# A change to a kernel

A Trainium2 kernel in raw Bass. Each change is traced through the code before it is run; then its result is given, and at the end why.

## The inputs

The reference program's inputs, by name, type and shape:

~~~text
L0_attn_x: float32 [2, 1024, 128]
L0_attn_miu_x: float32 [1, 1, 128]
L0_attn_lambda_: float32 [5, 1, 1, 128]
L0_attn_A_lora: float32 [128, 160]
L0_attn_B_lora: float32 [5, 32, 128]
L0_attn_td_miu: float32 [1, 1, 128]
L0_attn_td_A: float32 [128, 64]
L0_attn_td_B: float32 [64, 128]
L0_attn_u: float32 [2, 64]
L0_attn_Wr: float32 [128, 128]
L0_attn_Wk: float32 [128, 128]
L0_attn_Wv: float32 [128, 128]
L0_attn_Wg: float32 [128, 128]
L0_attn_Wo: float32 [128, 128]
L0_attn_gn_gamma: float32 [128]
L0_attn_gn_beta: float32 [128]
L0_ffn_router_w: float32 [128, 16]
L0_ffn_w1: float32 [16, 128, 256]
L0_ffn_b1: float32 [16, 256]
L0_ffn_w2: float32 [16, 256, 128]
L0_ffn_b2: float32 [16, 128]
L0_c: float32 [2, 128]
L0_wmod: float32 [128, 768]
L1_attn_Wq: float32 [128, 512]
L1_attn_Wk: float32 [128, 512]
L1_attn_Wv: float32 [128, 512]
L1_attn_Wo: float32 [512, 128]
L1_ffn_gate_w: float32 [8, 128]
L1_ffn_w1: float32 [8, 128, 704]
L1_ffn_w2: float32 [8, 704, 128]
L1_ffn_w3: float32 [8, 128, 704]
L1_c: float32 [2, 128]
L1_wmod: float32 [128, 768]
~~~

## The kernel

This version passes the check below. Parts that the changes do not touch are left out, as marked.

~~~python
from contextlib import ExitStack
import numpy as np
import concourse.bass as bass
from concourse import mybir
F32 = mybir.dt.float32
I32 = mybir.dt.int32
U32 = mybir.dt.uint32
ALU = mybir.AluOpType
ACT = mybir.ActivationFunctionType
AX = mybir.AxisListType
P = 128
BATCH, SEQ, C = 2, 1024, 128
CHUNKS = SEQ // P
TILES = BATCH * CHUNKS
LN_EPS = 1e-5
RW_HEADS, RW_DIM = 2, 64
LORA = 32
MIXES = 5
TD_RANK = 64
LEAF = 32
# ... lines 21 to 27 left out
BATCHES = ((0, 4), (4, 6), (6, 7), (7, 8))
W0 = 2 * F0 + 3
PAY0 = C
# ... lines 31 to 36 stand in the diff
TAIL1 = F1 - FULL1 * P
T1 = 256
ROUTED1 = CHUNKS - 1
# ... lines 40 to 51 left out
def shape_constants():
    i = np.arange(P)
    row, col = i[:, None], i[None, :]
    parts = {}
    parts["ident"] = (row == col)
# ... lines 57 to 66 stand in the diff
        leaf.append((s // (2 * m) == t // (2 * m)) & (s % (2 * m) < m) & (t % (2 * m) >= m))
    parts["leaf"] = np.concatenate(leaf, axis=1)
    parts["iota16"] = np.broadcast_to(np.arange(E0), (P, E0))
    parts["iota15"] = np.broadcast_to(np.arange(EXTRA0), (P, EXTRA0))
    parts["first16"] = np.broadcast_to(P * np.arange(E0), (P, E0))
    parts["full16"] = parts["first16"] + P
    parts["to_over16"] = OVER0 - parts["full16"]
    parts["iota_tile"] = np.broadcast_to(np.concatenate([np.arange(WIDE1), np.arange(NARROW1)]), (P, TABLE1))
    parts["pair"] = 2 * (row + SEQ * np.repeat(np.arange(BATCH), 2) - P) + np.tile(np.arange(2), BATCH)
    parts["base4"] = (row == 0) * CAP1 * np.arange(E1_LIVE)[None, :]
    parts["spare1"] = 2 * BATCH * SEQ + row + P * np.arange(2)[None, :]
    at, cols = {}, 0
    for name, a in parts.items():
        at[name] = (cols, cols + a.shape[1])
        cols += a.shape[1]
    return at, np.concatenate([np.asarray(a, np.float32) for a in parts.values()], axis=1)
CONST_AT, _ = shape_constants()
CONST_COLS = max(b for _, b in CONST_AT.values())
def bass_adaln_stack(nc, t, out):
    ctx = ExitStack()
    with ctx:
        def sb(name, shape, dt=F32):
            return ctx.enter_context(nc.sbuf_tensor(name, shape, dt))
        def sem(name):
            return ctx.enter_context(nc.semaphore(name))
        const = sb("const", [P, CONST_COLS])
        def cst(name):
            a, b = CONST_AT[name]
            return const[:, a:b]
# ... lines 96 to 101 left out
        quad = ctx.enter_context(nc.psum_tensor("quad", [P, 4, 512], F32))
        bank = [quad[:, i, :] for i in range(4)]
        bank.append(None)
        pair = ctx.enter_context(nc.psum_tensor("pair", [P, 1024], F32))
# ... lines 106 to 166 left out
def rwkv_phase(nc, t, const, x_sb, x_bc, eps_pow, mod_col, mod_row, bank, pair, cst, W0T, mv, rstd, W1, s_w1, s_w2,
               sbw_all, h_all, blank, s_fill, router, s_router, gate, s_gate1, wall, s_wall, mx, oh, idf, ends,
               slot, s_sent):
    with ExitStack() as ctx:
        def sb(name, shape, dt=F32):
            return ctx.enter_context(nc.sbuf_tensor(name, shape, dt))
        def sem(name):
            return nc.alloc_semaphore(name)
# ... lines 175 to 189 left out
        FIRST, NEXT, REST = (0, 1), (1, 4), (4, CHUNKS)
# ... lines 191 to 284 left out
        new = sb("r_new", [P, len(BATCHES), E0 + 1])
# ... lines 286 to 306 left out
        def _(sp):
# ... lines 308 to 338 left out
            sp.dma_start(staged[TAIL1:P, :, 2 * F1 + MAIN1:],
                         blank[TAIL1:P, 0:1, 0:C].to_broadcast([P - TAIL1, E1_LIVE, C])).then_inc(s_w2, 16)
            sp.dma_start(t["moe0_slots"][0:USED_ROWS, :].rearrange("(q p) n -> p q n", p=P),
                         blank[:, 0:1, 0:C].to_broadcast([P, USED_ROWS // P, C])).then_inc(s_slab, 16)
            sp.dma_start(wall[:, :, :], t["experts0"].rearrange("e p n -> p e n")).then_inc(s_wall, 16)
            slots = t["moe1_slots"].rearrange("(q k p) n -> k p q n", k=2, p=P)
            for k in range(2):
                sp.dma_start(slots[k], blank[:, k:k + 1, :].to_broadcast([P, SLOTS1 // T1, PAY])).then_inc(s_fill, 16)
# ... lines 347 to 360 left out
        def _(dve):
# ... lines 362 to 365 left out
            dve.memset(new[:, 0, 0:1], 0.0).then_inc(s_zero, 1)
# ... lines 367 to 381 left out
            def columns(layer):
                dve.wait_ge(s_cols, layer + 1)
                cols = bank[3][:, layer * 4:(layer + 1) * 4].rearrange("p (n b) -> p n b", n=2)
                for n in range(2):
                    dve.tensor_scalar(mod_col[:, layer, n, :], cols[:, n, :], float(n), None, ALU.add).then_inc(s_colv, 1)
# ... lines 387 to 400 left out
            def norm_rows_of(layer):
                dve.wait_ge(s_rows, 2 * layer + 2)
                srows = bank[4 + layer][:, :].rearrange("p (k b n) -> p k b n", k=2, b=BATCH)
                for k in range(2):
                    dve.tensor_scalar(sbw_all[:, layer, k], srows[:, k], float(k), None, ALU.add).then_inc(s_sbw, 1)
# ... lines 406 to 529 left out
                dve.tensor_tensor_scan(ends[:, k, :], cst("ones")[:, 0:E0 + 1], new[:, k, :], 0.0, ALU.mult,
                                       ALU.add).then_inc(s_place, 1)
# ... lines 532 to 635 left out
        def _(pool):
# ... lines 637 to 652 left out
            def shifts(c0, c1):
                done = 2 * ((FIRST, NEXT, REST).index((c0, c1)) - 1)
# ... lines 655 to 752 left out
        def _(act):
# ... lines 754 to 771 left out
            def norm(n):
                act.wait_ge(s_shift, 2 if n < NEXT[1] else 4)
                for b in range(BATCH):
                    c = n + b * CHUNKS
                    act.activation(xn[:, b, :], x_bc[:, b, n, :], ACT.Identity, bias=shift0[:, c:c + 1],
                                   scale=rstd[:, c:c + 1]).then_inc(s_xn, 1)
# ... lines 778 to 826 left out
            def step(i, q, prepare, tail):
# ... lines 828 to 852 left out
                if prepare:
                    act.wait_ge(s_ktT, i + 1)
                    act.activation(ktm[:, :, :], bank[4][:, 0:N].rearrange("p (b n) -> p b n", b=BATCH),
                                   ACT.Copy).then_inc(s_ktm, 1)
# ... lines 857 to 860 left out
                act.activation(att[0:64, :, 64:128], scores[0:64, :, 160:224], ACT.Copy).then_inc(s_off, 1)
                act.activation(att[0:32, :, 32:64], scores[0:32, :, 224:256], ACT.Copy).then_inc(s_off, 1)
                act.activation(att[64:96, :, 96:128], scores[64:96, :, 224:256], ACT.Copy).then_inc(s_off, 1)
# ... lines 864 to 873 left out
        def _(pe):
# ... lines 875 to 893 left out
            def lora(n):
                pe.wait_ge(s_xm, n + 1)
                pe.matmul(bank[1][:, 0:N], a_lora[:, 0:P], xm[:, :, :].rearrange(flat), start=True, stop=True)
                pe.matmul(bank[1][3 * LORA:4 * LORA, N:2 * N], a_lora[:, P:P + LORA], xm[:, :, :].rearrange(flat),
                          start=True, stop=True, tile_position=(0, 3 * LORA)).then_inc(s_lora, 1)
            def mix(n):
# ... lines 900 to 902 left out
                for f in range(4):
                    rows = slice(f * LORA, (f + 1) * LORA)
                    pe.matmul(mixed(f), b_pad[rows, f, :], lh[rows, :], start=True, stop=True,
                              tile_position=(f * LORA, 0))
                rows = slice(3 * LORA, 4 * LORA)
                pe.matmul(mixed(4), b_last[rows, :], lh4[rows, :], start=True, stop=True,
                          tile_position=(3 * LORA, 0)).then_inc(s_mix, 1)
# ... lines 910 to 947 left out
            def leaf_scores(slot, k_op, r_op):
                for u in range(4):
                    h, b = u // 2, u % 2
                    rows = slice(h * RW_DIM, (h + 1) * RW_DIM)
                    for k in range(4):
                        cols = slice(b * P + k * LEAF, b * P + (k + 1) * LEAF)
                        pe.matmul(pair[k * LEAF:(k + 1) * LEAF, u * 256 + slot * LEAF:u * 256 + (slot + 1) * LEAF],
                                  k_op[rows, cols], r_op[rows, cols], start=True, stop=True,
                                  tile_position=(h * RW_DIM, k * LEAF))
# ... lines 957 to 984 left out
            def first_rows(k):
                out, first, count, wide = blocks(k)
# ... lines 987 to 994 left out
            def ranks(k):
                out, first, count, wide = blocks(k)
# ... lines 997 to 1004 left out
            def step(i, q, prepare, tail):
# ... lines 1006 to 1055 left out
                for b in range(BATCH):
                    for h in range(RW_HEADS):
                        rows, at = slice(h * RW_DIM, (h + 1) * RW_DIM), (h * BATCH + b) * 256
                        last = pe.matmul(pair[0:64, at + 160:at + 224], kl[6][rows, b * P:b * P + 64],
                                         rl[6][rows, b * P + 64:b * P + 128], start=True, stop=True,
                                         tile_position=(h * RW_DIM, 0))
# ... lines 1062 to 1091 left out
                for b in range(BATCH):
                    for h in range(RW_HEADS):
                        cols = slice(h * RW_DIM, (h + 1) * RW_DIM)
                        last = pe.matmul(bank[5][cols, N + b * P + h * RW_DIM:N + b * P + (h + 1) * RW_DIM],
                                         ktm[:, b, cols], v_sb[:, b, cols], start=True, stop=True,
                                         tile_position=(0, h * RW_DIM), skip_group_check=True)
# ... lines 1098 to 1115 left out
def gather_results(pool, t, yt, slot, c, s_back):
    for b in range(BATCH):
        n = b * CHUNKS + c
        pool.indirect_dma_start(out=yt[:, n, :], out_offset=None, in_=t["moe0_slots"],
                                in_offset=bass.IndirectOffsetOnAxis(ap=slot[:, n:n + 1], axis=0)).then_inc(s_back[c], 16)
def expert_phase(nc, t, const, bank, cst, wall, s_wall, h_all, ends, s_sent, mx, gate,
                 gate_rows, s_gate, yt, weight, slot, s_back):
    with ExitStack() as ctx:
        def sb(name, shape, dt=F32):
            return ctx.enter_context(nc.sbuf_tensor(name, shape, dt))
        def sem(name):
            return nc.alloc_semaphore(name)
# ... lines 1128 to 1179 left out
        def _(act):
            act.wait_ge(s_grow, 1)
            act.activation(gate_rows[:, :, :], bank[6][:, 0:E1_LIVE * C].rearrange("p (e n) -> p e n", e=E1_LIVE),
                           ACT.Copy).then_inc(s_growc, 1)
            act.activation(weight[:, :], mx[:, :, 0], ACT.Exp, scale=-1.0).then_inc(s_exp, 1)
# ... lines 1185 to 1190 left out
        def _(dve):
            for k in range(len(BATCHES)):
                dve.tensor_tensor(le[:, :, k, :], ends[0:1, k, None, 1:].to_broadcast([1, EXTRA0, E0]),
                                  cst("iota15")[0:1, :, None].to_broadcast([1, EXTRA0, E0]), ALU.is_le).then_inc(s_step, 1)
# ... lines 1195 to 1262 left out
def layer1_phase(nc, t, const, x_sb, x_bc, eps_pow, sbw, mod_col, mod_row, quad, bank, pair, cst, hT_all, W, s_w1, s_w2,
                 s_fill, gate_rows, yt, weight, slot0, s_back, wall, h_all, out):
    with ExitStack() as ctx:
        def sb(name, shape, dt=F32):
            return ctx.enter_context(nc.sbuf_tensor(name, shape, dt))
        def sem(name):
            return nc.alloc_semaphore(name)
        PER = BATCH * GROUPS
        UNITS = CHUNKS * PER
        LAST = UNITS - PER
        D = HL_DIM
        H = range(HPG)
        J = range(GROUPS)
        qk = [sb(f"h_qk{k}", [P, 2, P]) for k in range(PER)]
# ... lines 1277 to 1287 stand in the diff
        s_zero, s_proj, s_qkv = sem("h_s_zero"), sem("h_s_proj"), sem("h_s_qkv")
        s_tok, s_kqt, s_ng, s_outc = sem("h_s_tok"), sem("h_s_kqt"), sem("h_s_ng"), sem("h_s_outc")
# ... lines 1290 to 1295 stand in the diff
        nmv = sb("g_mv", [P, BATCH, 2])
        nrstd = sb("g_rstd", [P, BATCH])
# ... lines 1298 to 1306 left out
        cum = sb("g_cum", [P, BATCH, E])
# ... lines 1308 to 1313 left out
        cnt_i = sb("g_cnt_i", [1, E], I32)
# ... lines 1315 to 1356 left out
        s_cnt, s_tab, s_table = sem("g_s_cnt"), sem("g_s_tab"), sem("g_s_table")
# ... lines 1358 to 1382 left out
        def unit(i, k, d):
            return i + (k + d) // PER, (k + d) % PER
        def live(i, k, d, last=UNITS):
            return not isinstance(i, int) or 0 <= i * PER + k + d < last
        def upto(n, most):
            return min(n, most) if isinstance(n, int) else n
        def filled(i, k):
            return upto(i * PER + k + 2, UNITS + 3)
        def steps(eng, step):
            step(0, -2)
            step(0, -1)
            for i in range(2):
                for k in range(PER):
                    step(i, k)
            for n in range(0, CHUNKS - 3):
                for k in range(PER):
                    step(n + 2, k)
            for k in range(PER + 3):
                step(CHUNKS - 1, k)
        USUAL = {"stats": 3, "normalise": 4, "logits": 5, "top2": 6, "rank": 7, "slots": PER}
        def routed(i, k, part):
            for m in (i - 2, i - 1, i):
                if 0 <= m < ROUTED1 and (i - 1 - m) * PER + k == USUAL[part]:
                    return m
# ... lines 1407 to 1412 stand in the diff
            return n * len(F) + f
        def halves(n):
# ... lines 1415 to 1422 left out
        def up_bank(n, f):
            return quad[:, block_of(n, f) % 4, :]
# ... lines 1425 to 1430 left out
        COUNT = (CHUNKS - 1, PER + 1)
        LATE = 3
        @block.tensor
        def _(pe):
# ... lines 1435 to 1442 left out
            pe.wait_ge(s_w1, 16 * 5)
            pe.sem_inc(s_qkv, 2)
# ... lines 1445 to 1453 stand in the diff
                b, j = q // GROUPS, q % GROUPS
                cols = slice(j * P, (j + 1) * P)
# ... lines 1456 to 1458 left out
                pe.wait_ge(s_qkv, (now + 3) * 2)
# ... lines 1460 to 1467 left out
            def token_major(i, k):
                now = i * PER + k
                pe.wait_ge(s_kqt, upto((now + 2) * 2, UNITS * 2 + 2))
                pe.wait_ge(s_ng, upto(now + 2, UNITS + 3))
                if k % GROUPS == 3 and live(i, k, -4):
                    pe.wait_ge(s_outc, i * BATCH + (k - 3) // GROUPS)
                last = None
                if live(i, k, 1):
                    q = unit(i, k, 1)[1]
                    pe.wait_ge(s_qkv, (now + 3) * 2)
                    pe.transpose(token[:, 0:P], qk[q][:, 1, :], cst("ident"))
# ... lines 1479 to 1489 stand in the diff
                if last is not None:
                    last.then_inc(s_tok, 1)
            def products(i, k):
                now = i * PER + k
                pe.wait_ge(s_mask, now + 2)
                last = None
# ... lines 1496 to 1536 stand in the diff
                pe.nop(nofuse=True)
# ... lines 1538 to 1574 stand in the diff
                if (i, k) == (CHUNKS - 1, PER + 1):
                    pe.wait_ge(s_mask, UNITS + 3)
                    up(0, 0)
                    up(0, 1)
                if (i, k) == (CHUNKS - 1, PER + 2):
                    up(0, 2)
                    up(0, 3)
                if live(i, k, 2):
                    project(i, k)
                if live(i, k, 1) or live(i, k, -1) or live(i, k, -3):
# ... lines 1585 to 1602 stand in the diff
                    pe.wait_ge(f_x[n % NB], n // NB * 16 + 16)
                else:
                    pe.wait_ge(r_h, CHUNKS * BATCH)
# ... lines 1606 to 1624 left out
            def down(n):
# ... lines 1626 to 1629 left out
                for k in range(halves(n)):
                    if n:
                        pe.wait_ge(f_y, before(n - 1) + min(k + 1, halves(n - 1)))
                    cols = slice(k * P, (k + 1) * P)
                    for f in range(FULL1):
                        pe.matmul(acc[k], hid[n % 2][:, f, cols], w[:, 2 * F1 + f * C:2 * F1 + (f + 1) * C],
                                  start=(f == 0), stop=False)
                    pe.matmul(acc[k], hid[n % 2][:, FULL1, cols], w[:, 2 * F1 + MAIN1:], start=False,
# ... lines 1638 to 1644 stand in the diff
                    up(n, 0)
                    up(n, 1)
                    down(n - 1)
# ... lines 1648 to 1655 left out
        def _(act):
            act.sem_inc(s_x, BATCH)
            def enter(c, b):
                act.wait_ge(p_turn, c * BATCH + b + 1)
                act.activation(hT_all[:, b * CHUNKS + c, :], entering(c, b), ACT.Identity, bias=mod_col[:, 1, 0, b:b + 1],
                               scale=mod_col[:, 1, 1, b:b + 1]).then_inc(p_hT, 1)
            for b in range(BATCH):
                enter(0, b)
            def step(i, k):
                now = i * PER + k
                if (i, k) == (CHUNKS - 1, PER):
                    turn(0)
                if (i, k) == (CHUNKS - 1, PER + 2):
                    act.activation(warm[:, :], cst("ones")[:, 0:1], ACT.Silu)
                    silu(0, 0)
                    silu(0, 1)
                if live(i, k, 2):
                    q = unit(i, k, 2)[1]
                    act.wait_ge(s_proj, now + 3)
                    act.activation(qk[q][:, :, :], proj[:, 0:2 * P].rearrange("p (k n) -> p k n", k=2),
                                   ACT.Copy).then_inc(s_qkv, 1)
                    act.activation(vt[q][:, :], proj[:, 2 * P:3 * P], ACT.Copy,
                                   scale=cst("decay_inv")[:, 0:1]).then_inc(s_qkv, 1)
                    if enters(i, k):
                        enter(*enters(i, k))
                if live(i, k, 1):
# ... lines 1682 to 1694 stand in the diff
                    act.wait_ge(s_tok, filled(i, k))
                    act.wait_ge(s_x, m * BATCH + (b + 1))
                    act.activation(added[b][:, :], token[:, 3 * P:4 * P], ACT.Copy,
                                   scale=cst("decay_out")[:, 0:1]).then_inc(s_outc, 1)
                if live(i, k, 0):
                    act.wait_ge(s_left, now + 1)
# ... lines 1701 to 1707 stand in the diff
                    weigh(m)
            def weigh(m):
                act.wait_ge(r_gap, m + 1)
                act.activation(eg[:, :], gap[:, :], ACT.Exp).then_inc(r_eg, 1)
            def turn(n):
                act.wait_ge(f_turn, n + 1)
                act.activation(x_of(n)[:, 0:halves(n) * P], turned[:, 0:halves(n) * P], ACT.Copy).then_inc(f_xT, 1)
# ... lines 1715 to 1733 left out
        def _(dve):
# ... lines 1735 to 1756 left out
            for k in range(PER):
                dve.memset(states[k][:, :], 0.0).then_inc(s_zero, 1)
            for q in range(2):
                dve.memset(hid[q][TAIL1:P, FULL1, :], 0.0).then_inc(f_blank, 1)
            dve.memset(lg[:, :, :], -3.0e38).then_inc(s_zero, 1)
# ... lines 1762 to 1768 stand in the diff
                for b in range(BATCH):
                    dve.bn_stats(nst[:, b, :], x_bc[:, b, bass.ds(m, 1), :]).then_inc(r_st, 1)
                dve.wait_ge(r_st, m * 4 + 2)
                dve.nop(nofuse=True)
# ... lines 1773 to 1791 left out
            def top2(m, count=True):
# ... lines 1793 to 1804 left out
                dve.tensor_tensor(oh[:, :, :, :],
                                  cst("iota16")[:, None, None, 0:E].to_broadcast([P, BATCH, 2, E]),
                                  idf[:, :, :, None].to_broadcast([P, BATCH, 2, E]), ALU.is_equal).then_inc(r_oh, 1)
# ... lines 1808 to 1812 left out
                dve.tensor_tensor(cum[:, 1, :], cum[:, 0, :], ohs[:, 0, :], ALU.add).then_inc(r_cum, 1)
            def ranked(m):
# ... lines 1815 to 1818 left out
                dve.tensor_tensor(place[:, :, :, :], oh[:, :, :, :],
                                  ranks.rearrange("p (b e) -> p b e", b=BATCH)[:, :, None, :]
                                  .to_broadcast([P, BATCH, 2, E]), ALU.mult).then_inc(r_place, 1)
            def slots(m):
# ... lines 1823 to 1825 left out
                dve.tensor_tensor(cum[:, 0, :], cum[:, 1, :], ohs[:, 1, :], ALU.add).then_inc(r_cum, 1)
# ... lines 1827 to 1830 left out
            def weights(m):
# ... lines 1832 to 1835 left out
                dve.reciprocal(pay[:, :, 0, C + 1], den[:, :]).then_inc(r_cw, 1)
                dve.wait_ge(r_cw, m * 3 + 2)
# ... lines 1838 to 1858 stand in the diff
                if m == EARLY_CHUNK:
                    early_table()
                for name, part in (("stats", stats), ("normalise", normalise), ("logits", logits), ("top2", top2)):
                    m = routed(i, k, name)
                    if m is not None:
                        part(m)
                a = 0 if live(i, k, 1) else 2
# ... lines 1866 to 1873 stand in the diff
                if 0 <= i < CHUNKS - 1 and k == 2:
# ... lines 1875 to 1881 stand in the diff
                dve.max(full_mx[:, :], full[:, :]).then_inc(s_full, 1)
                dve.wait_ge(s_full, 2)
# ... lines 1884 to 1887 left out
                dve.tensor_scalar(full_base[:, :], full_e[:, :], float(CAP1), None, ALU.mult).then_inc(s_full, 1)
                dve.tensor_tensor(full_oh[:, :], cst("iota16")[0:1, 0:E], full_e[:, 0:1].to_broadcast([1, E]),
# ... lines 1890 to 1892 left out
                dve.scalar_tensor_tensor(out=full_row[:, :], in0=cst("iota16")[0:1, 0:EARLY1], scalar=float(T1),
                                         in1=full_base[:, 0:1].to_broadcast([1, EARLY1]), op0=ALU.mult, op1=ALU.add)\
                    .then_inc(s_early, 1)
            def table():
# ... lines 1897 to 1901 left out
                dve.tensor_scalar(cnt_i[:, :], cnt_i[:, :], 7, None, ALU.logical_shift_right).then_inc(s_tab, 1)
                dve.wait_ge(s_tab, 4)
                dve.tensor_scalar(pairs_i[:, :], cnt_i[:, :], 1, None, ALU.logical_shift_right).then_inc(s_tab, 1)
                dve.tensor_copy(ends[:, :], cnt_i[:, :]).then_inc(s_tab, 1)
# ... lines 1906 to 1920 left out
                dve.tensor_tensor_scan(pair_ends[:, :], cst("ones")[0:1, 0:E], npair[:, :], 0.0, ALU.mult,
                                       ALU.add).then_inc(s_tab, 1)
                dve.wait_ge(s_tab, 10)
                dve.tensor_scalar(taken[:, 1:], pair_ends[:, :], float(WIDE1), None, ALU.min).then_inc(s_tab, 1)
# ... lines 1925 to 1932 left out
                dve.tensor_tensor_scan(ends[:, :], cst("ones")[0:1, 0:E], rest[:, :], 0.0, ALU.mult,
                                       ALU.add).then_inc(s_tab, 1)
# ... lines 1935 to 1947 left out
                dve.tensor_scalar(expert_of[:, :], te[:, :], float(E - 1), None, ALU.min).then_inc(s_tab, 1)
# ... lines 1949 to 1966 left out
                dve.tensor_scalar(row_of[:, wide], rt[:, wide], float(T1), None, ALU.mult).then_inc(s_tab, 1)
                dve.wait_ge(s_tab, 27)
                dve.tensor_scalar(row_of[:, narrow], rt[:, narrow], float(P), None, ALU.mult).then_inc(s_table, 1)
# ... lines 1970 to 2035 left out
        def _(pool):
# ... lines 2037 to 2055 left out
            def products(m):
                for b in range(BATCH):
                    pool.wait_ge(r_h, m * BATCH + (b + 1))
                    pool.tensor_tensor(gprod[:, b, :, :], gate_rows[:, :, :],
                                       pays[m % 2][:, b, 0:1, 0:C].to_broadcast([P, E, C]), ALU.mult).then_inc(r_gl, 1)
            def payload(m):
# ... lines 2062 to 2065 left out
                pool.tensor_scalar(pay[:, :, :, C], pay[:, :, :, C], float(4 * P), None, ALU.add).then_inc(r_pay, 1)
            def ready(m):
# ... lines 2068 to 2070 left out
                pool.nop(nofuse=True)
            def send(m, b, k):
                pay, slot = pays[m % 2], slots_of[m % 2]
                pool.indirect_dma_start(out=t["moe1_slots"], out_offset=bass.IndirectOffsetOnAxis(
                    ap=slot[:, b * 2 + k:b * 2 + k + 1], axis=0), in_=pay[:, b, k, :], in_offset=None)\
# ... lines 2076 to 2079 left out
            for q in range(2):
                pool.tensor_scalar(pays[q][:, :, :, C], cst("pair").rearrange("p (b k) -> p b k", b=BATCH),
                                   float(2 * P * (q - 1)), None, ALU.add).then_inc(s_gset, 1)
            pool.wait_ge(s_gset, 4)
            spread(0)
# ... lines 2085 to 2091 stand in the diff
                                        in_offset=bass.IndirectOffsetOnAxis(ap=slot0[:, n:n + 1], axis=0))\
                    .then_inc(s_back[c], 16)
            def chunk(i, first=2, last=False):
                if first >= 2:
# ... lines 2096 to 2100 left out
                if first >= 1:
# ... lines 2102 to 2155 left out
            for b in range(BATCH):
                part = slice(b * CHUNKS, b * CHUNKS + ROUTED1)
# ... lines 2158 to 2161 left out
                pool.tensor_tensor(back[b][:, :, 0, :], back[b][:, :, 0, :],
                                   mod_row[:, 1, 1, b:b + 1, :].to_broadcast([P, ROUTED1, C]), ALU.mult).then_inc(f_sum, 1)
                pool.wait_ge(f_sum, b * 3 + 2)
                pool.tensor_tensor(x_sb[:, part, :], x_sb[:, part, :], back[b][:, :, 0, :], ALU.add).then_inc(f_sum, 1)
        @block.sync
        def _(sp):
# ... lines 2168 to 2180 left out
            def load(n):
                s = halves(n)
                rows, at = (full_row, n) if n < EARLY1 else (row_of, entry(n))
                row = sp.value_load(rows[0:1, at:at + 1], min_val=0, max_val=SLOTS1 - s * P)
# ... lines 2185 to 2264 left out
~~~

## The check

Each version is built for the chip and then run in the instruction-level simulator with its race detector on. The run must end, and the outputs must be finite and agree with the reference within bounds. A version can fail by a data race, a semaphore race, a deadlock, NaN or inf, wrong values, a read of memory that it has not written, or a refusal by the build. The simulator fills memory that was never written with NaN and refuses most reads of bytes that still belong to an earlier tile.

## Change 1, to the kernel above

~~~diff
--- before.py
+++ after.py
@@ -31,6 +31,7 @@
 HL_HEADS, HL_DIM = 16, 32
 GROUPS = HL_HEADS * HL_DIM // P
 HPG = P // HL_DIM
+HL_SUB = 64
 GAMMA = 0.99
 E1, E1_LIVE, F1 = 8, 4, 704
 FULL1 = F1 // P
@@ -57,10 +58,12 @@
     parts["before"] = (row < col)
     parts["ones"] = np.ones((P, P))
     parts["head2"] = (row // RW_DIM == col // RW_DIM)
-    parts["causal"] = np.concatenate([row <= col, row < col, row <= col], axis=1)
+    early, late = row % HL_SUB, np.arange(HL_SUB)[None, :]
+    parts["causal"] = np.concatenate([early <= late, early < late, early <= late], axis=1)
     parts["decay_row"] = np.broadcast_to(GAMMA ** (col + 1.0), (P, P))
     parts["decay_out"] = GAMMA ** (row + 1.0)
     parts["decay_inv"] = GAMMA ** -(row + 1.0)
+    parts["decay_half"] = np.where(row < HL_SUB, 1.0, GAMMA ** P)
     s, t = row % LEAF, np.arange(LEAF)[None, :]
     leaf = [(s // 2 == t // 2) & (s <= t)]
     for m in (2, 4, 8, 16):
@@ -1277,11 +1280,13 @@
         vt = [sb(f"h_vt{k}", [P, P]) for k in range(PER)]
         kqt = [sb(f"h_kqt{k}", [P, 2, P]) for k in range(PER)]
         kg = [sb(f"h_kg{k}", [P, 2, P]) for k in range(PER)]
-        masked = [sb(f"h_masked{k}", [P, HPG, 3 * P]) for k in range(4)]
+        S = HL_SUB
+        masked = [sb(f"h_masked{k}", [P, HPG, 3 * S]) for k in range(4)]
         aT = [sb(f"h_aT{k}", [P, P]) for k in range(PER)]
         gT = [sb(f"h_gT{k}", [P, P]) for k in range(PER)]
         oT = [sb(f"h_oT{k}", [P, P]) for k in range(PER)]
         states = [sb(f"h_state{k}", [P, 3 * D]) for k in range(PER)]
+        mids = [sb(f"h_mid{k}", [P, 3 * D]) for k in range(4)]
         added = [sb(f"h_added{b}", [P, C]) for b in range(BATCH)]
         proj, token, left, right = pair[:, 0:512], pair[:, 512:1024], bank[4], bank[5]
         ranks = left[:, 3 * P + 8:3 * P + 8 + BATCH * E1_LIVE]
@@ -1290,6 +1295,7 @@
         s_row, s_mask, s_left, s_gc, s_oc = (sem("h_s_row"), sem("h_s_mask"), sem("h_s_left"), sem("h_s_gc"),
                                              sem("h_s_oc"))
         s_right, s_ac, s_st = sem("h_s_right"), sem("h_s_ac"), sem("h_s_st")
+        s_midkv, s_midg, s_first = sem("h_s_midkv"), sem("h_s_midg"), sem("h_s_first")
         s_gated, s_x = sem("h_s_gated"), sem("h_s_x")
         E = E1_LIVE
         nst = sb("g_st", [P, BATCH, 6])
@@ -1407,6 +1413,8 @@
             return None
         def head(h):
             return slice(h * D, (h + 1) * D)
+        def half(r):
+            return slice(r * S, (r + 1) * S)
         def beside(h):
             return (h + 1) % HPG
         def block_of(n, f):
@@ -1445,9 +1453,6 @@
             pe.sem_inc(s_kqt, 2)
             pe.sem_inc(s_ng, 3)
             pe.sem_inc(s_mask, 1)
-            pe.sem_inc(s_gc, 1)
-            pe.sem_inc(s_oc, 3)
-            pe.sem_inc(s_ac, 1)
             def project(i, k):
                 now = i * PER + k
                 m, q = unit(i, k, 2)
@@ -1479,11 +1484,13 @@
                     last = pe.transpose(token[:, P:2 * P], qk[q][:, 0, :], cst("ident"))
                 if live(i, k, -1):
                     q = unit(i, k, -1)[1]
-                    pe.wait_ge(s_gc, now + 1)
+                    pe.wait_ge(s_gc, now)
                     last = pe.transpose(token[:, 2 * P:3 * P], gT[q][:, :], cst("ident"))
                 if k % GROUPS == 2 and live(i, k, -3):
                     q = unit(i, k, -3)[1]
-                    pe.wait_ge(s_oc, now + 1)
+                    pe.wait_ge(s_oc, now - 2)
+                    if (i, k) == (CHUNKS - 1, PER + 2):
+                        pe.wait_ge(s_tab, 1)
                     for j in J:
                         last = pe.matmul(token[:, 3 * P:4 * P], oT[q - GROUPS + 1 + j][:, :], W["o"][:, j, :],
                                          start=(j == 0), stop=(j == GROUPS - 1))
@@ -1496,41 +1503,125 @@
                 if live(i, k, 1):
                     q = unit(i, k, 1)[1]
                     for a in range(2):
-                        for h in H:
-                            last = pe.matmul(quad[:, h, a * P:(a + 1) * P], qk[q][head(h), 1 - a, :],
-                                             qk[q][head(h), a, :], start=True, stop=True, tile_position=(h * D, 0))
+                        for r in range(2):
+                            for h in H:
+                                last = pe.matmul(quad[half(r), h, a * S:(a + 1) * S], qk[q][head(h), 1 - a, half(r)],
+                                                 qk[q][head(h), a, half(r)], start=True, stop=True,
+                                                 tile_position=(h * D, r * S))
                 if live(i, k, -1):
                     q = unit(i, k, -1)[1]
-                    pe.wait_ge(s_ac, now + 1)
-                    for h in H:
-                        last = pe.matmul(quad[:, h, 2 * P:3 * P], qk[q][head(h), 0, :], aT[q][head(h), :], start=True,
-                                         stop=True, tile_position=(h * D, 0))
+                    pe.wait_ge(s_ac, now)
+                    for r in range(2):
+                        for h in H:
+                            last = pe.matmul(quad[half(r), h, 2 * S:3 * S], qk[q][head(h), 0, half(r)],
+                                             aT[q][head(h), half(r)], start=True, stop=True,
+                                             tile_position=(h * D, r * S))
                 if last is not None:
                     last.then_inc(s_row, 1)
-            def from_states(i, k):
+            def banks_free(i, k):
                 now = i * PER + k
-                pe.wait_ge(s_gc, upto(now + 1, UNITS + 1))
-                pe.wait_ge(s_ac, upto(now + 1, UNITS + 1))
-                pe.wait_ge(s_oc, now + 1)
-                pe.wait_ge(s_st, upto(now + 6, UNITS))
+                if now >= 1:
+                    pe.wait_ge(s_gc, upto(now, UNITS))
+                    pe.wait_ge(s_ac, upto(now, UNITS))
+                if now >= 0:
+                    pe.wait_ge(s_midkv, upto(now + 1, UNITS))
+                if now >= 2:
+                    pe.wait_ge(s_midg, now - 1)
+                if now >= 3:
+                    pe.wait_ge(s_st, upto(now - 2, LAST))
+                    pe.wait_ge(s_oc, now - 2)
                 m = routed(i, k, "slots")
                 if m is not None:
                     pe.wait_ge(r_place, m * 2 + 1)
                 pe.nop(nofuse=True)
+            def chunk_left(i, k, r, part, first):
+                new = masked[(k - 1) % 4]
+                for h in H:
+                    k_op = kg[k][half(r), 1, head(h)] if part else vt[k][half(r), head(h)]
+                    last = pe.matmul(left[head(h), part * P + r * S:part * P + (r + 1) * S], k_op,
+                                     new[half(r), h, 0:S] if part else new[half(r), h, S:2 * S], start=first,
+                                     stop=True, tile_position=(r * S, h * D), skip_group_check=True)
+                return last
+            def chunk_right(i, k, r, part, first):
+                new, old = masked[(k - 1) % 4], masked[(k - 3) % 4]
+                q = unit(i, k, -2)[1]
+                for h in H:
+                    k_op = kg[q][half(r), 0, head(h)] if part else vt[q][half(r), head(h)]
+                    last = pe.matmul(right[head(beside(h)), half(r)], k_op,
+                                     old[half(r), h, 0:S] if part else new[half(r), h, 2 * S:3 * S], start=first,
+                                     stop=True, tile_position=(r * S, beside(h) * D), skip_group_check=True)
+                return last
+            def chunk_first(i, k):
+                for part in range(2):
+                    if live(i, k, 0):
+                        last = chunk_left(i, k, 0, part, part == 0)
+                    if live(i, k, -2):
+                        last = chunk_right(i, k, 1, part, part == 0)
+                if live(i, k, 0) or live(i, k, -2):
+                    last.then_inc(s_first, 1)
+            def from_states(i, k):
+                now = i * PER + k
                 q = unit(i, k, -2)[1]
                 for part in range(2):
+                    for r in range(2):
+                        if live(i, k, 0):
+                            for h in H:
+                                of = mids[now % 4] if r else states[k]
+                                pe.matmul(left[head(h), part * P + r * S:part * P + (r + 1) * S],
+                                          of[head(h), D:2 * D] if part else of[head(h), 2 * D:3 * D],
+                                          qk[k][head(h), 1 - part, half(r)], start=False, stop=True,
+                                          tile_position=(h * D, h * D), skip_group_check=True)
+                        if live(i, k, -2):
+                            for h in H:
+                                of = mids[(now - 2) % 4] if r else states[q]
+                                pe.matmul(right[head(beside(h)), half(r)],
+                                          of[head(h), 0:D] if part else of[head(h), 2 * D:3 * D],
+                                          qk[q][head(h), 0, half(r)] if part else aT[q][head(h), half(r)],
+                                          start=False, stop=True, tile_position=(h * D, beside(h) * D),
+                                          skip_group_check=True)
+            def chunk_second(i, k):
+                now = i * PER + k
+                last_left, last_right = None, None
+                if now >= 0:
+                    pe.wait_ge(s_first, now + 1)
+                for part in range(2):
                     if live(i, k, 0):
-                        for h in H:
-                            pe.matmul(left[head(h), part * P:(part + 1) * P],
-                                      states[k][head(h), (0 if part else 2 * D):(D if part else 3 * D)],
-                                      qk[k][head(h), 1 - part, :], start=(part == 0), stop=False,
-                                      tile_position=(h * D, h * D), skip_group_check=True)
+                        last_left = chunk_left(i, k, 1, part, False)
                     if live(i, k, -2):
-                        for h in H:
-                            pe.matmul(right[head(beside(h)), 0:P],
-                                      states[q][head(h), (2 - part) * D:(3 - part) * D],
-                                      qk[q][head(h), 0, :] if part else aT[q][head(h), :], start=(part == 0),
-                                      stop=False, tile_position=(h * D, beside(h) * D), skip_group_check=True)
+                        last_right = chunk_right(i, k, 0, part, False)
+                near, far, done = live(i, k, 1), live(i, k, -1), live(i, k, -2, LAST)
+                if near:
+                    pe.wait_ge(s_kqt, (now + 3) * 2)
+                n, m, q = unit(i, k, 1)[1], unit(i, k, -1)[1], unit(i, k, -2)[1]
+                if near:
+                    for h in H:
+                        last_right = pe.matmul(right[head(h), P + D:P + 2 * D], kqt[n][half(0), 0, head(h)],
+                                               kg[n][half(0), 1, head(h)], start=now < 0, stop=True,
+                                               tile_position=(0, h * D), skip_group_check=True)
+                if done:
+                    for h in H:
+                        last_left = pe.matmul(left[head(h), 2 * P:2 * P + 2 * D], kqt[q][half(1), 0, head(h)],
+                                              kg[q][half(1), :, head(h)], start=False, stop=True,
+                                              tile_position=(S, h * D), skip_group_check=True)
+                if near:
+                    for h in H:
+                        last_right = pe.matmul(right[head(h), P + 2 * D:P + 3 * D], kqt[n][half(0), 1, head(h)],
+                                               vt[n][half(0), head(h)], start=False, stop=True,
+                                               tile_position=(0, h * D), skip_group_check=True)
+                if done:
+                    for h in H:
+                        last_left = pe.matmul(left[head(h), 2 * P + 2 * D:2 * P + 3 * D], kqt[q][half(1), 1, head(h)],
+                                              vt[q][half(1), head(h)], start=False, stop=True,
+                                              tile_position=(S, h * D), skip_group_check=True)
+                if last_left is not None:
+                    last_left.then_inc(s_left, 1)
+                if far:
+                    pe.wait_ge(s_ng, now + 3)
+                    for h in H:
+                        last_right = pe.matmul(right[head(h), P:P + D], kqt[m][half(0), 0, head(h)],
+                                               kg[m][half(0), 0, head(h)], start=False, stop=True,
+                                               tile_position=(0, h * D), skip_group_check=True)
+                last_right.then_inc(s_right, 1)
             def rank(m):
                 pe.wait_ge(r_ohs, m + 1)
                 pe.wait_ge(r_cum, m * 2 + 1)
@@ -1538,37 +1629,6 @@
                 pe.matmul(ranks, cst("before"), ohs[:, :, :].rearrange("p b e -> p (b e)"), start=True, stop=False)
                 pe.matmul(ranks, cst("ones"), cum[:, :, :].rearrange("p b e -> p (b e)"), start=False,
                           stop=True).then_inc(r_rank, 1)
-            def from_chunk(i, k):
-                new, old = masked[(k - 1) % 4], masked[(k - 3) % 4]
-                if live(i, k, 0):
-                    for h in H:
-                        pe.matmul(left[head(h), 0:P], vt[k][:, head(h)], new[:, h, P:2 * P], start=False,
-                                  stop=True, tile_position=(0, h * D), skip_group_check=True)
-                    for h in H:
-                        last = pe.matmul(left[head(h), P:2 * P], kg[k][:, 0, head(h)], new[:, h, 0:P], start=False,
-                                         stop=True, tile_position=(0, h * D), skip_group_check=True)
-                    last.then_inc(s_left, 1)
-                last = None
-                if live(i, k, -2):
-                    q = unit(i, k, -2)[1]
-                    for h in H:
-                        pe.matmul(right[head(beside(h)), 0:P], vt[q][:, head(h)], new[:, h, 2 * P:3 * P], start=False,
-                                  stop=False, tile_position=(0, beside(h) * D), skip_group_check=True)
-                    for h in H:
-                        last = pe.matmul(right[head(beside(h)), 0:P], kg[q][:, 1, head(h)], old[:, h, 0:P],
-                                         start=False, stop=True, tile_position=(0, beside(h) * D),
-                                         skip_group_check=True)
-                if live(i, k, -2, LAST):
-                    q = unit(i, k, -2)[1]
-                    for h in H:
-                        pe.matmul(right[head(h), P:P + 2 * D], kqt[q][:, 0, head(h)], kg[q][:, :, head(h)],
-                                  start=False, stop=True, tile_position=(0, h * D), skip_group_check=True)
-                    for h in H:
-                        last = pe.matmul(right[head(h), P + 2 * D:P + 3 * D], kqt[q][:, 1, head(h)],
-                                         vt[q][:, head(h)], start=False, stop=True, tile_position=(0, h * D),
-                                         skip_group_check=True)
-                if last is not None:
-                    last.then_inc(s_right, 1)
             def step(i, k):
                 if (i, k) == (CHUNKS - 1, PER):
                     turn(0)
@@ -1585,18 +1645,21 @@
                     token_major(i, k)
                 m = routed(i, k, "rank")
                 if m is not None:
-                    pe.wait_ge(s_ac, i * PER + k + 1)
+                    pe.wait_ge(s_ac, i * PER + k)
+                    pe.wait_ge(s_st, i * PER + k - 2)
                     rank(m)
                 if (i, k) == COUNT:
                     pe.wait_ge(r_cum, ROUTED1 * 2)
-                    pe.wait_ge(s_ac, UNITS + 1)
-                    pe.matmul(left[:, 3 * P:3 * P + E], cst("ones"), cum[:, 0, :], start=True,
+                    pe.wait_ge(s_ng, UNITS + 3)
+                    pe.matmul(token[:, 0:E], cst("ones"), cum[:, 0, :], start=True,
                               stop=True).then_inc(s_cnt, 1)
                 if live(i, k, 1) or live(i, k, -1) or live(i, k, -2):
                     products(i, k)
-                if live(i, k, 0) or live(i, k, -2):
+                if live(i, k, 1) or live(i, k, 0) or live(i, k, -2):
+                    banks_free(i, k)
+                    chunk_first(i, k)
                     from_states(i, k)
-                    from_chunk(i, k)
+                    chunk_second(i, k)
             def turn(n):
                 pe.wait_ge(f_xT, n)
                 if n < TILES1:
@@ -1638,7 +1701,10 @@
                               stop=True).then_inc(f_down, 1)
             steps(pe, step)
             pe.wait_ge(s_tab, 1)
-            pe.wait_ge(s_oc, UNITS + 3)
+            pe.wait_ge(s_oc, UNITS)
+            pe.wait_ge(s_ac, UNITS)
+            pe.wait_ge(s_st, LAST)
+            pe.wait_ge(s_midg, UNITS)
             pe.wait_ge(r_place, (ROUTED1 - 1) * 2 + 1)
             for n in range(NT):
                 if n:
@@ -1682,13 +1748,13 @@
                     q = unit(i, k, 1)[1]
                     act.wait_ge(s_tok, filled(i, k))
                     act.activation(kqt[q][:, :, :], token[:, 0:2 * P].rearrange("p (k n) -> p k n", k=2), ACT.Copy,
-                                   scale=GAMMA ** P).then_inc(s_kqt, 1)
-                    act.activation(kg[q][:, 0, :], token[:, 0:P], ACT.Copy,
+                                   scale=cst("decay_half")[:, 0:1]).then_inc(s_kqt, 1)
+                    act.activation(kg[q][:, 1, :], token[:, 0:P], ACT.Copy,
                                    scale=cst("decay_inv")[:, 0:1]).then_inc(s_kqt, 1)
                 if live(i, k, -1):
                     q = unit(i, k, -1)[1]
                     act.wait_ge(s_tok, filled(i, k))
-                    act.activation(kg[q][:, 1, :], token[:, 2 * P:3 * P], ACT.Copy, scale=-1.0).then_inc(s_ng, 1)
+                    act.activation(kg[q][:, 0, :], token[:, 2 * P:3 * P], ACT.Copy, scale=-1.0).then_inc(s_ng, 1)
                 if k % GROUPS == 2 and live(i, k, -3):
                     m, q = unit(i, k, -3)
                     b = q // GROUPS
@@ -1701,7 +1767,9 @@
                     act.activation(gT[k][:, :], left[:, 0:P], ACT.Copy).then_inc(s_gc, 1)
                 if live(i, k, -2):
                     q = unit(i, k, -2)[1]
-                    act.wait_ge(s_right, now - 1)
+                    act.wait_ge(s_right, now + 2)
+                    act.wait_ge(s_midkv, upto(now + 2, UNITS))
+                    act.wait_ge(s_midg, upto(now, UNITS))
                     act.activation(oT[q][:, :], right[:, 0:P], ACT.Copy).then_inc(s_oc, 1)
                 m = routed(i, k, "rank")
                 if m is not None:
@@ -1762,7 +1830,6 @@
             dve.memset(full[:, :], -1.0).then_inc(s_zero, 1)
             dve.tensor_copy(cum[:, 0, :], cst("base4")).then_inc(s_zero, 1)
             dve.wait_ge(s_zero, PER + 3)
-            dve.sem_inc(s_st, PER)
             centred(0)
             def stats(m):
                 dve.wait_ge(s_x, m * BATCH + 2 * BATCH)
@@ -1838,21 +1905,27 @@
                 dve.tensor_tensor(pay[:, :, 1, C + 1], eg[:, :], pay[:, :, 0, C + 1], ALU.mult).then_inc(r_cw, 1)
             def step(i, k):
                 now = i * PER + k
+                if live(i, k, 0) or live(i, k, -2):
+                    dve.wait_ge(s_right, now + 1)
+                if live(i, k, 0):
+                    dve.tensor_tensor(mids[now % 4][:, D:3 * D], states[k][:, D:3 * D], right[:, P + D:P + 3 * D],
+                                      ALU.add).then_inc(s_midkv, 1)
+                if live(i, k, -2):
+                    q = unit(i, k, -2)[1]
+                    dve.tensor_tensor(mids[(now - 2) % 4][:, 0:D], states[q][:, 0:D], right[:, P:P + D], ALU.add)\
+                        .then_inc(s_midg, 1)
                 if live(i, k, -1):
                     q = unit(i, k, -1)[1]
-                    dve.wait_ge(s_left, now)
-                    dve.wait_ge(s_gc, now + 1)
+                    dve.wait_ge(s_gc, now)
                     dve.tensor_tensor(aT[q][:, :], left[:, P:2 * P], cst("decay_row"), ALU.mult).then_inc(s_ac, 1)
-                if live(i, k, -3):
-                    dve.wait_ge(s_right, now - 2)
-                    dve.wait_ge(s_oc, now + 1)
                 m = routed(i, k, "slots")
                 if m is not None:
                     ranked(m)
                 if live(i, k, -3, LAST):
                     q = unit(i, k, -3)[1]
-                    dve.scalar_tensor_tensor(out=states[q][:, :], in0=states[q][:, :], scalar=GAMMA ** P,
-                                             in1=right[:, P:P + 3 * D], op0=ALU.mult, op1=ALU.add).then_inc(s_st, 1)
+                    dve.scalar_tensor_tensor(out=states[q][:, :], in0=mids[(now - 3) % 4][:, :], scalar=GAMMA ** P,
+                                             in1=left[:, 2 * P:2 * P + 3 * D], op0=ALU.mult, op1=ALU.add)\
+                        .then_inc(s_st, 1)
                 if m is not None:
                     slots(m)
                     weights(m)
@@ -1866,8 +1939,8 @@
                 z = 3 if live(i, k, -1) else 2
                 if live(i, k, 1) or live(i, k, -1):
                     dve.wait_ge(s_row, now + 2)
-                    dve.tensor_tensor(masked[k % 4][:, :, a * P:z * P], quad[:, :, a * P:z * P],
-                                      cst("causal")[:, None, a * P:z * P].to_broadcast([P, HPG, (z - a) * P]),
+                    dve.tensor_tensor(masked[k % 4][:, :, a * S:z * S], quad[:, :, a * S:z * S],
+                                      cst("causal")[:, None, a * S:z * S].to_broadcast([P, HPG, (z - a) * S]),
                                       ALU.mult).then_inc(s_mask, 1)
                 if 0 <= i < CHUNKS - 1 and k == 1:
                     join(i + 1)
@@ -1875,7 +1948,7 @@
                     centred(i + 1)
                 if (i, k) == COUNT:
                     dve.wait_ge(s_cnt, 1)
-                    dve.tensor_scalar(cnt_i[:, :], left[0:1, 3 * P:3 * P + E], float(P - 1), None, ALU.add)\
+                    dve.tensor_scalar(cnt_i[:, :], token[0:1, 0:E], float(P - 1), None, ALU.add)\
                         .then_inc(s_tab, 1)
             def early_table():
                 dve.wait_ge(s_full, 1)
@@ -2085,7 +2158,7 @@
             pool.wait_ge(s_fill, 32)
             gather_results(pool, t, yt, slot0, 1, s_back)
             def behind(i, k):
-                pool.wait_ge(s_right, i * PER + k - 1)
+                pool.wait_ge(s_right, i * PER + k + 2)
             def gather(c, b):
                 n = b * CHUNKS + c
                 pool.indirect_dma_start(out=yt[:, n, :], out_offset=None, in_=t["moe0_slots"],
~~~

### Trace

1. Hunks in order.
 - HL_SUB=64; "causal" becomes three 64-column masks, and "decay_half" is new.
 - `masked` tiles shrink to 3*S columns; four `mids` tiles are new.
 - Semaphores s_midkv, s_midg and s_first are new; `half(r)` is new.
 - PE start credits on s_gc (1), s_oc (3) and s_ac (1) go.
 - token_major: the s_gc and s_oc waits are lowered, and an s_tab wait is added at (7, 10).
 - products: half-sized blocks in quad. `banks_free`, `chunk_first`, `from_states` and `chunk_second` replace from_states/from_chunk in left (bank[4]) and right (bank[5]).
 - rank: waits on s_ac and s_st. COUNT: the matmul moves to token[:, 0:E]. The PE tail waits change.
 - ACT: kqt scale, kg slots swapped, oT waits.
 - DVE: the `sem_inc(s_st, PER)` credit goes; mids are computed, the state comes from mids and left, and cnt_i reads token.
 - Pool: `behind` waits for now + 2.

2. Constants. GROUPS = 16*32/128 = 4, PER = 8, CHUNKS = 8, UNITS = 64, LAST = 56, ROUTED1 = 7. `steps` runs now = -2 up to 7*8+10 = 66, all Python integers.

3. Masks. Causal parts are [128, 64], and `row % HL_SUB` repeats the triangle in both halves. DVE multiplies a*S:z*S of quad by a*S:z*S of causal; PE writes a*S columns in both partition halves. Shapes agree: [128, 4, 192] at most. Each unit's first-half effect on its second half must come from `mids`.

4. s_right. `last_right.then_inc(s_right, 1)` runs whenever chunk_second runs, now = -1..65. Is last_right ever None? At -1 near holds; at 63 and 64 far holds; at 65 live(-2) gives chunk_right. After step now the count is now+2: 1 at -1, 2 at 0, 67 at 65. DVE waits now+1, the previous step's product; ACT and Pool wait now+2. At 65 ACT asks for 67. Reachable.

5. s_left and s_first. last_left is set for now = 0..63, so the count is now+1, matching ACT's `wait_ge(s_left, now + 1)`. s_first increments for now = 0..65, also now+1, as chunk_second asks. At now = 64, live(-2) is unit 62, so `last` exists.

6. banks_free against the removed credits. DVE's aT at live(-1) makes s_ac equal now after step now; PE asks min(now, 64). ACT's gT makes s_gc equal now+1; PE asks now. s_midkv is now+1 after step now, asked as such, capped at 64. s_midg is now-1, asked exactly, 64 at the last call. s_oc is now-1, asked now-2. These counts order DVE and ACT reads of left and right before PE's overwrite, since each increment is attached to its reading instruction.

7. s_st. The only printed increment after the change is the `scalar_tensor_tensor` under `live(i, k, -3, LAST)`, so 0 <= now-3 < 56, now = 3..58, one each. After step now the count is now-2, ending at 56. The credit `dve.sem_inc(s_st, PER)` is removed, and the new PE tail waits for exactly LAST. banks_free caps with `upto(now - 2, LAST)`. Does every new s_st wait carry the cap?

8. It does not in step: `pe.wait_ge(s_st, i * PER + k - 2)` before `rank(m)`. `routed(i, k, "rank")` returns m when (i-1-m)*8 + k == 7 and 0 <= m < 7.
 - First: i = 1, k = 7, m = 0, now = 15: waits for 13, and DVE step 15 supplies the 13th.
 - Middle: i = 4, k = 7, now = 39: waits for 37, met.
 - i = 6, k = 7, m = 5, now = 55: waits for 53, met.
 - Last: i = 7, k = 7, m = 6, 0 <= 6 < 7, now = 63: waits for 61.
 The total is 56, so the last wait cannot be met. The old wait at this place was only s_ac 64, within 65.

9. Could that call be skipped? `steps` runs step(CHUNKS - 1, k) for k in range(11), which includes k = 7, and the body of `routed` is printed whole. COUNT at (7, 9) waits for r_cum of ROUTED1 * 2 = 14, which also needs chunk 6 ranked. Even with the old credit of 8 the total would be 64, but that credit is gone. PE stops at now = 63; ACT then waits for s_left 64, DVE soon for s_right, Pool for later counts. The hang is independent of timing.

10. right's written-bits. The near matmul uses `start=now < 0`. At now = -1 it clears the bank's bits in each quadrant and sets those of columns P+D:P+2D; the next near group sets P+2D:P+3D. At now = 0 live(-2) is false, so no chunk_right start occurs in right, and near uses start False on set bits. The Trainium skill's PSUM page says such a matmul adds, and DVE reads do not clear bits. Unit 1 receives unit 0's product too, and unit 2 at now = 1 receives three. At now = 2 chunk_right with start=True clears. On the printed lines mids for units 1 and 2 are wrong, and their states carry it forward. This is a second fault, visible only in compared outputs.

11. left's bits. At now = 0 chunk_left part 0 starts each of the four quadrants; part 1, the r = 1 columns and the 2P region then find clear bits and overwrite on first touch. rank's start=True at 3P+8 comes before the step's chunk_first and after earlier groups are read. This part holds.

12. Row tiles. chunk_left r = 0 uses rows 0-63, and from_states for h = 2 uses rows 64-95 into the same left quadrant 2. `s_first` is waited only after from_states. The skill's PSUM page warns that different row tiles may collide in one bank and quadrant. Whether that is a bank conflict on silicon, and whether the race detector models two PE writes this way, is not shown.

13. New operands. mids take one SBUF and one PSUM input on DVE, and the state update likewise: legal, with fp32 written. mids D:3D is written at step now and 0:D at step now+2, before the state at now+3 reads all; four slots suffice for the three-step life, and banks_free waits cover PE's reads through s_midkv and s_midg. The state itself is read by DVE for 0:D at live(-2) and rewritten at live(-3), after.
 COUNT in token[:, 0:E]: kqt's last reading ended at now = 62, and the added s_tab wait at (7, 10) keeps the output projection behind cnt_i's read. Fine.

14. Weighing. The uncapped s_st wait of 61 against a total of 56 stops PE on every schedule before any output can be compared, so it precedes the wrong sums of step 10. The row-tile overlap of step 12 is only possible. The forecast is a hang at the rank of chunk 6.

Verdict before the run: it deadlocks (chance of passing: 3 in 100).

### Result

The version deadlocked.

~~~text
DeadlockException: Deadlock detected!
simulate(): machine quiescent with 12 timeline(s) still parked — deadlock:
  Core 0: PE is stuck at I-13002 (EventSemaphore, just before kernel.py:1629): h_s_st (Sem165) is 56 and must be >= 61. Everything found on this core that adds to it has run; DVE I-16364 (TensorScalarPtr, kernel.py:1926) is the last in program order.
  Core 0: ACT is stuck at I-14988 (Activation, kernel.py:1767): h_s_left (Sem160) is 63 and must be >= 64. PE I-13083 (Matmult, kernel.py:1541) would add 1, but comes 75 instructions after I-13002, where PE is stuck.
  Core 0: PL is stuck at I-17334 (EventSemaphore, just before kernel.py:2147): r1_slot (Sem196) is 6 and must be >= 7. DVE I-16448 (TensorCopy, kernel.py:1897) would add 1, but comes 7 instructions after I-16436, where DVE is stuck.
  Core 0: SP is stuck at I-17635 (TensorLoad, kernel.py:2247): g_s_
~~~

## Trying a fix

Steps 7 to 9 found this: PE is stuck at h_s_st 56 needing 61, the uncapped wait before rank(6) at now = 63; ACT's 63 of 64 follows. The cap at LAST repairs it. Step 10's accumulation onto set bits is also mended: near must start at now = 0 and 1.

~~~diff
--- before.py
+++ after.py
@@ -1597,5 +1597,5 @@
                     for h in H:
                         last_right = pe.matmul(right[head(h), P + D:P + 2 * D], kqt[n][half(0), 0, head(h)],
-                                               kg[n][half(0), 1, head(h)], start=now < 0, stop=True,
+                                               kg[n][half(0), 1, head(h)], start=now < 2, stop=True,
                                                tile_position=(0, h * D), skip_group_check=True)
                 if done:
@@ -1647,5 +1647,5 @@
                 if m is not None:
                     pe.wait_ge(s_ac, i * PER + k)
-                    pe.wait_ge(s_st, i * PER + k - 2)
+                    pe.wait_ge(s_st, upto(i * PER + k - 2, LAST))
                     rank(m)
                 if (i, k) == COUNT:
~~~

All 56 state updates can satisfy the capped wait, and the printed counts through now = 66 are reachable. At now = 0 and 1 the near start clears old bits after s_midkv confirms the read; far then overwrites, and chunk_right starts the bank from now = 2. Remaining risks are the row-tile overlap of step 12 and left-out lines after now = 63, which the first run never reached on PE. Chance of passing: 82 in 100.

The patched version passed the check.

The pass shows both edits together suffice for the simulator; the patched version was not run on a chip. The cap cures the hang: it asks for 56, the count after the last state update, and gives up no needed order. The `now < 2` hunk agrees with the recount of step 10, but no run tested it alone. The forecast's "far then overwrites" holds at now = 1; at now = 0 far is false. No part of the change is given up.

## Why change 1 failed

The rule comes from the code and the message: a semaphore wait above the total of all increments never ends. The passing kernel had only the `s_ac` wait at this place. The cap keeps the order, for after unit 55 no state update reads `left`. A chip would hang too, since no increment is missing because of the simulator (not run on a chip).

The second rule, by the count of step 10: a group that is to overwrite columns whose bits are set needs the bits cleared first, as by a start, or, by the PSUM page, a memset of the columns to 0.

The trace in hindsight. Steps 7 to 9 decided it; 13, 53 and 61 against a total of 56 recount correctly.

Step 9 is false in "DVE soon for s_right": at now = 63 DVE passes `s_right` 64, and the next printed wait that it cannot pass is `dve.wait_ge(s_row, now + 2)`, 65, which PE has not given. DVE likely stops there; the message does not name its semaphore.

Step 10's second fault recounts as right: `start=now < 0` sums units 0 to 2. The patched version removes it, but no run showed it alone.

Step 12's row-tile doubt stays open: the patched version leaves those lines as they were, and its simulator pass settles nothing about the chip.

To carry over. When a semaphore's increments end before the loop does, compare every wait on it, old or newly added, at its last trip with the total of its increments and any starting credit. Include waits placed before side calls such as `rank`; a cap on one wait does not cover the next.
